# A change to a kernel

A Trainium2 kernel in raw Bass. Each change is traced through the code before it is run; then its result is given, and at the end why.

## The inputs

From the reference program:

~~~python
kernel_name = 'mk_flamingo_gated_d4_seqx_r8_c6f1cf'
~~~

The reference program's inputs, by name, type and shape:

~~~text
x: float32 [4, 256, 128]
ctx_1024: float32 [4, 256, 128]
mask_BxSxS2_bk0: bool [4, 256, 256]
g_xattn: float32 [4]
g_ffn: float32 [4]
L0_xattn_Wq: float32 [128, 128]
L0_xattn_Wk: float32 [128, 128]
L0_xattn_Wv: float32 [128, 128]
L0_xattn_Wo: float32 [128, 128]
L0_ffn_W_Q: float32 [128, 128]
L0_ffn_W_K: float32 [128, 128]
L0_ffn_W_O: float32 [128, 128]
L0_ffn_W_inv: float32 [128, 128]
L0_ffn_V_fwd: float32 [8, 128, 64]
L0_ffn_W_fwd: float32 [8, 128, 64]
L0_ffn_U_fwd: float32 [8, 128, 64]
L0_ffn_b_fwd: float32 [8, 128]
L0_ffn_V_inv: float32 [8, 128, 64]
L0_ffn_W_inv_exp: float32 [8, 128, 64]
L0_ffn_U_inv: float32 [8, 128, 64]
L0_ffn_b_inv: float32 [8, 128]
L0_ffn_router_w1: float32 [128, 128]
L0_ffn_router_b1: float32 [128]
L0_ffn_router_w2: float32 [8, 128]
L0_ffn_router_b2: float32 [8]
L0_ffn_alpha_bi: float32 []
L0_ffn_expert_bias: float32 [8]
L1_xattn_Wq: float32 [1024, 128]
L1_xattn_Wkv: float32 [2048, 128]
L1_xattn_Wo: float32 [128, 1024]
L1_xattn_nbias: float32 [1]
L1_ffn_centroids: float32 [8, 128]
L1_ffn_gamma: float32 [8, 128]
L1_ffn_beta: float32 [8, 128]
L1_ffn_W1: float32 [8, 512, 128]
L1_ffn_b1: float32 [8, 512]
L1_ffn_W2: float32 [8, 128, 512]
L1_ffn_b2: float32 [8, 128]
L2_ffn_kernel: float32 [128, 128]
L2_ffn_bias: float32 [128]
L2_ffn_a: float32 [128, 16]
L2_ffn_b: float32 [16, 128]
L3_xattn_ln_l_w: float32 [128]
L3_xattn_ln_l_b: float32 [128]
L3_xattn_ln_c_w: float32 [128]
L3_xattn_ln_c_b: float32 [128]
L3_xattn_Wq: float32 [128, 1024]
L3_xattn_Wkv: float32 [128, 2048]
L3_xattn_Wo: float32 [1024, 128]
L3_xattn_bo: float32 [128]
L3_ffn_gate_w: float32 [8, 128]
L3_ffn_gate_k: float32 [8, 128, 512]
L3_ffn_up_k: float32 [8, 128, 512]
L3_ffn_down_k: float32 [8, 512, 128]
L3_ffn_sh_gate: float32 [128, 256]
L3_ffn_sh_up: float32 [128, 256]
L3_ffn_sh_down: float32 [256, 128]
~~~

## The kernel

This version passes the check below. Parts that the changes do not touch are left out, as marked.

~~~python
from contextlib import ExitStack
import numpy as np
import concourse.bass as bass
from concourse import mybir
F32 = mybir.dt.float32
F32R = mybir.dt.float32r
U8 = mybir.dt.uint8
ALU = mybir.AluOpType
ACT = mybir.ActivationFunctionType
AX = mybir.AxisListType
P = 128
B, S, D = 4, 256, 128
# ... lines 13 to 15 left out
HALF = 512
# ... lines 17 to 22 left out
NQ = 4
# ... lines 24 to 52 left out
        self.eng, self.sem = eng, sem
# ... lines 54 to 74 left out
        self.sem, self.per, self.passes = sem, per, passes
    def at(self, call, i, k):
        return i * self.per + (call * self.per * self.passes + k)
def build(nc, x, ctx_tok, ctx_t, mask, small, wa0, wf0, wb1, wf1, wa2, wb3, wf3, out):
    stack = ExitStack()
    with stack:
        def sb(name, shape, dt=F32):
            return stack.enter_context(nc.sbuf_tensor(name, shape, dt))
        def sem(name):
            return stack.enter_context(nc.semaphore(name))
# ... lines 85 to 108 left out
        RB1, RA2, CAP = 0, NQ * W_B, NQ * W_B + NG * W_A
        cap = raw_b[:, CAP:CAP + B * 2 * S].rearrange("p (b k q) -> p b k q", b=B, k=2)
        NWF, NWR = 8192, 9472
        wf = sb("work", [P, NWF])
# ... lines 113 to 117 left out
        ps = stack.enter_context(nc.psum_tensor("banks", [P, 8, HALF], F32))
        def bank(i, n=1):
            return ps[:, i, :] if n == 1 else ps[:, i:i + n, :].rearrange("p a b -> p (a b)")
# ... lines 121 to 146 left out
        def norm_dve_tokens(dve, order, n, src, dst):
# ... lines 148 to 155 left out
            nc.vector.tensor_scalar(ve[:, :], mv[:, :, 1], EPS, None, ALU.add).then_inc(s_ve, 1)
# ... lines 157 to 160 left out
            order.step(nc.vector.tensor_scalar(rt[:, :], rt[:, :], -0.5, 1.5, ALU.mult, ALU.add))
# ... lines 162 to 168 left out
        def norm_pe(pe, n, m):
            for h in range(2):
                for t in range(4 * h, 4 * h + 4):
                    pe.wait_ge(s_xn, NT * n + t + 1)
                    last = nc.tensor.transpose(ps[:, 6 + h, (t % 4) * P:(t % 4 + 1) * P], xn[:, t, :], ident)
                last.then_inc(s_xt, 1)
        def norm_act(act, m, w=None, b=None):
            for h in range(2):
# ... lines 177 to 180 left out
                else:
                    ins = nc.scalar.activation(half(xf, h), bank(6 + h), ACT.Identity, bias=b, scale=w)
# ... lines 183 to 188 left out
        def back_pe(pe):
            for h in range(2):
                for t in range(4):
                    last = nc.tensor.transpose(ps[:, 6 + h, t * P:(t + 1) * P],
                                               out_t[:, (4 * h + t) * P:(4 * h + t + 1) * P], ident)
                last.then_inc(s_rt, 1)
        def tokens_pe(src, w):
            for h in range(2):
                for t in range(4):
                    last = nc.tensor.matmul(ps[:, 6 + h, t * P:(t + 1) * P],
                                            src[:, (4 * h + t) * P:(4 * h + t + 1) * P], w, start=True, stop=True)
                last.then_inc(s_rt, 1)
        def back_dve(dve, order, r, n, signal=None):
            for h in range(2):
                dve.wait_ge(s_rt, 2 * r + h + 1)
                t = res[:, 4 * h:4 * h + 4, :].rearrange("p t d -> p (t d)")
                ins = nc.vector.scalar_tensor_tensor(out=t, in0=bank(6 + h), scalar=gate[:, n:n + 1], in1=t,
                                                     op0=ALU.mult, op1=ALU.add)
# ... lines 207 to 212 left out
        A = signals("a", NG, w=2, q=4, hi=4, y=4, km=8, v=2, mx=16, red=16, m2=2, mt=2, yf=2, s=8, p=8, pv=8,
# ... lines 214 to 229 left out
        def small_passes(eng, slot):
            with eng.Fori(0, NG - 1) as i:
# ... lines 232 to 235 left out
        def small_pe(pe, c, m):
            def at(i, name, k):
                pe.wait_ge(A[name].sem, A[name].at(c, i, k))
# ... lines 239 to 245 left out
            def maxima(i, x, n):
# ... lines 247 to 251 left out
                for j in range(j0, j0 + 2):
                    last = nc.tensor.matmul(ps[:, 6 + n % 2, (j % 2) * S:(j % 2 + 1) * S],
# ... lines 254 to 256 left out
            def maxima_back(i, x):
                at(i, "m2", x + 1)
                for t in range(4):
                    last = nc.tensor.transpose(ps[:, 5, t * P:(t + 1) * P],
                                               a_m2[:, 4 * (x % 2) + t, :, :].rearrange("p j c -> p (j c)"), ident)
                last.then_inc(A["mt"].sem, 1)
            def scores(x, u):
                b, kb = 2 * (x % 2) + u // 2, u % 2
                for j in range(GH):
                    last = nc.tensor.matmul(ps[:, 2 * (u % 2) + j // 2, (j % 2) * S:(j % 2 + 1) * S],
# ... lines 267 to 269 left out
            def values(i, x, u):
# ... lines 271 to 273 left out
                for j in range(GH):
                    last = nc.tensor.matmul(ps[BLK * j:BLK * (j + 1), 4, (u // 2) * S:(u // 2 + 1) * S],
# ... lines 276 to 278 left out
            def sums_back(i, x):
                at(i, "raw", x + 1)
                for t in range(4 * (x % 2), 4 * (x % 2) + 4):
                    last = nc.tensor.transpose(ps[:, 5, (t % 4) * P:(t % 4 + 1) * P],
# ... lines 283 to 323 left out
        def small_act(act, c):
# ... lines 325 to 330 left out
            def at(i, name, k):
                act.wait_ge(A[name].sem, A[name].at(c, i, k))
            def high(i, x, k, used=True):
                at(i, "q", 2 * x + k + 1)
                if used:
                    at(i, "y", 2 * (x - 1) + k + 1)
                nc.scalar.activation(half(a_hi, k), bank(5), ACT.Copy).then_inc(A["hi"].sem, 1)
            def value_tiles(i, x):
                t = slice(4 * (x % 2), 4 * (x % 2) + 4)
                nc.scalar.activation(a_vg[:, t, :, 0:DH8],
                                     vsrc[:, t, bass.ds((i + x // 2) * BLK, BLK)].rearrange("p t (j d) -> p t j d", j=GH),
                                     ACT.Copy).then_inc(A["v"].sem, 1)
            def slot(i, x, projecting, maxing):
                for u in range(4):
                    if projecting and u in (1, 3):
                        high(i, x + 2, u // 2)
# ... lines 347 to 349 left out
                    nc.scalar.activation(a_p[u % 2], bank(2 * (u % 2), 2), ACT.Exp,
                                         scale=float(1.0 / np.sqrt(np.float32(DH8)))).then_inc(A["p"].sem, 1)
                at(i, "pv", 4 * x + 4)
                nc.scalar.activation(half(a_raw, x % 2), bank(4), ACT.Copy).then_inc(A["raw"].sem, 1)
                if projecting:
                    value_tiles(i, x + 2)
            act.wait_ge(s_ainit, c + 1)
            for x in range(2):
                value_tiles(0, x)
            for x in range(2):
                for k in range(2):
                    high(0, x, k, used=x == 1)
# ... lines 362 to 372 left out
        def small_dve(dve, order, c, raw, r0):
            def at(i, name, k):
                dve.wait_ge(A[name].sem, A[name].at(c, i, k))
            def stack(i, x, k):
                at(i, "hi", 2 * x + k + 1)
                nc.vector.scalar_tensor_tensor(out=half((a_y, a_ky)[k], x % 2), in0=half(a_hi, k).bitcast(F32),
                                               scalar=col(("lo_q", "lo_k")[k]), in1=bank(5),
                                               op0=ALU.mult, op1=ALU.add).then_inc(A["y"].sem, 1)
            def masked_keys(i, x, heads=range(GH)):
                at(i, "y", 2 * x + 2)
                for j in heads:
                    nc.vector.tensor_scalar(half(a_km[j], x % 2), half(a_ky, x % 2).bitcast(F32), col("one_rows"),
                                            col("head", j, 1), ALU.add, ALU.mult).then_inc(A["km"].sem, 1)
# ... lines 386 to 398 left out
            def queries(i, x):
                at(i, "mt", x + 1)
                nc.vector.tensor_tensor(half(a_yf, x % 2), bank(5), half(a_y, x % 2).bitcast(F32), ALU.add)\
# ... lines 402 to 446 left out
            with dve.Fori(0, NG - 1) as i:
# ... lines 448 to 453 left out
        def small_out_pe(pe):
            pe.wait_ge(A["att"].sem, A["att"].at(0, NG, 0))
            for h in range(2):
                for t in range(4 * h, 4 * h + 4):
                    last = nc.tensor.transpose(ps[:, h, (t % 4) * P:(t % 4 + 1) * P], a_att[:, t, :], ident)
# ... lines 459 to 465 left out
        W = signals("w", NQ, w=2, qk=8, eh=12, el=12, vp=4, va=4, s=8, y=8, p=8, ps=8, pv=8, pvc=4, dn=4,
# ... lines 467 to 472 left out
        w_p = [wf[:, 2048 + 1024 * k:3072 + 1024 * k] for k in range(3)]
        w_ps = [wf[:, 5120 + 512 * k:5632 + 512 * k] for k in range(2)]
        w_pv, w_at, w_rec = wf[:, 6144:6656], wf[:, 6656:7168], wf[:, 7168:7424]
        w_den, w_ones = wf[:, 7680:7936], wf[:, 7936:7968]
        def wide_passes(eng, body):
            with eng.Fori(0, NQ - 1) as i:
                body(i, True)
            body(NQ - 1, False)
        def wide_pe(pe, c, m, raw, r0):
            def at(i, name, k):
                pe.wait_ge(W[name].sem, W[name].at(c, i, k))
            def project(i, k):
                p, h = k // 2 % 2, k % 2
                at(i, "w", 2 * (k // 4) + 2)
                for n in range(2):
# ... lines 488 to 491 left out
                    mm3(bank(6 + n), w, src).then_inc(W["qk"].sem, 1)
            def value_tiles(n):
                for t in range(2):
                    tile = slice((2 * (n % 4) + t) * P, (2 * (n % 4) + t + 1) * P)
                    last = mm3(ps[:, 6 + n % 2, t * QW:(t + 1) * QW], (ch[:, tile], cl[:, tile]),
                               [v[:, 2 * QW:3 * QW] for v in w_w])
                last.then_inc(W["vp"].sem, 1)
            def scores(i, g):
# ... lines 500 to 503 left out
                    at(i, "y", g - 1)
                for h in range(2):
                    for kb in range(2):
                        keys = slice(b * S + kb * P, b * S + (kb + 1) * P)
                        last = mm3(ps[:, 2 * (g % 2) + h, kb * S:(kb + 1) * S], [t[:, keys] for t in w_k[h]],
                                   [t[:, b * S:(b + 1) * S] for t in w_q])
                last.then_inc(W["s"].sem, 1)
            def values(i, g):
                b, p = g % 4, g // 4
                at(i, "p", g + 1)
                if g == 0:
                    at(i, "va", 4)
                elif g % 2 == 0:
                    at(i, "pvc", g // 2)
                for kb in range(2):
                    for h in range(2):
                        last = nc.tensor.matmul(ps[DH * h:DH * (h + 1), 4, (b % 2) * S:(b % 2 + 1) * S],
                                                w_v[:, 2 * b + kb, (2 * p + h) * DH:(2 * p + h + 1) * DH],
                                                w_p[g % 3][:, (2 * h + kb) * S:(2 * h + kb + 1) * S],
                                                start=kb == 0, stop=kb == 1)
                last.then_inc(W["pv"].sem, 1)
            def denominators(i, k):
                if k:
                    at(i, "at", k)
                at(i, "ps", 2 * k + 2)
                for h in range(2):
                    for b in range(2):
                        r = BLK * (2 * h + b)
                        last = nc.tensor.matmul(ps[r:r + BLK, 5, 0:S], w_ones, w_ps[b][:, h * S:(h + 1) * S],
                                                start=True, stop=True)
                last.then_inc(W["dn"].sem, 1)
            def spread(i, k):
                at(i, "rec", k + 1)
                for b in range(2):
                    last = nc.tensor.matmul(ps[:, 5, b * S:(b + 1) * S], col("spread", b * P, P), w_rec,
                                            start=True, stop=True)
                last.then_inc(W["rb"].sem, 1)
            def output(i, k):
                at(i, "at", k + 1)
                wo = raw[:, bass.ds(i * W_B + (r0 + 3 * QW + (k // 2) * P), P)]
                for t in range(4):
                    last = nc.tensor.matmul(ps[:, 6, t * P:(t + 1) * P], w_at[:, t * P:(t + 1) * P], wo,
                                            start=True, stop=True)
                last.then_inc(W["o"].sem, 1)
            def body(i, ahead):
                for g in range(8):
                    k = g // 2
                    values(i, g)
                    if g + 2 < 8 or ahead:
                        scores(i, g + 2)
                    if g % 2 == 0:
                        if k >= 1:
                            spread(i, k - 1)
                        if k < 2 or ahead:
                            at(i, "acc", (0, 0, 1, 2)[k])
                            if k == 0:
                                at(i, "va", 4)
                            if k == 1:
                                at(i, "el", 7)
                            project(i, k + 2)
                        if g == 6 and ahead:
                            at(i, "el", 16)
                            value_tiles(4)
                    else:
                        denominators(i, k)
                        if k == 3 and ahead:
                            at(i, "el", 18)
                            value_tiles(5)
                        if k == 1:
                            at(i, "el", 10)
                        elif k == 2:
                            at(i, "acc", 1)
                            if ahead:
                                at(i, "el", 13)
                        elif k == 3:
                            at(i, "acc", 2)
                            if ahead:
                                at(i, "va", 5)
                        if k >= 1:
                            output(i, k - 1)
# ... lines 584 to 593 stand in the diff
            project(0, 0)
            for n in range(4):
                if n < 2:
                    at(0, "el", (1, 3)[n])
                else:
                    at(0, "va", n - 1)
                value_tiles(n)
            at(0, "va", 4)
            project(0, 1)
            pe.wait_ge(s_winit, c + 1)
            scores(0, 0)
            scores(0, 1)
            at(0, "el", 6)
            wide_passes(pe, body)
        def wide_act(act, c, func, bias):
            def at(i, name, k):
                act.wait_ge(W[name].sem, W[name].at(c, i, k))
            def high(i, k):
                h = k % 2
                if k >= 2:
                    at(i, "s", 2 * k - 2)
                at(i, "qk", 2 * k + 1)
                nc.scalar.activation(half(w_q[0], h), bank(6), ACT.Copy).then_inc(W["eh"].sem, 1)
                at(i, "qk", 2 * k + 2)
                for j in range(2):
                    rows = slice(DH * j, DH * (j + 1))
                    nc.scalar.activation(half(w_k[j][0], h)[rows, :], ps[rows, 7, :], ACT.Copy)\
                        .then_inc(W["eh"].sem, 1)
            def sums(i, k):
                at(i, "pv", 2 * k + 2)
                if k:
                    at(i, "at", k)
                nc.scalar.activation(w_pv, bank(4), ACT.Copy).then_inc(W["pvc"].sem, 1)
            def value_tiles(i, n):
                if n >= 4:
                    at(i, "pv", 6 if n < 6 else 8)
                at(i, "vp", n + 1)
# ... lines 631 to 656 stand in the diff
            for j in range(2):
                rows = slice(DH * (1 - j), DH * (2 - j))
                for t in w_k[j]:
                    nc.gpsimd.memset(t[rows, :].bitcast(F32), 0.0).then_inc(s_wcl, 1)
                pool.wait_ge(s_wcl, 4 * c + 2 * (j + 1))
            nc.gpsimd.memset(w_ones, 1.0).then_inc(s_winit, 1)
            pool.wait_ge(s_winit, c + 1)
        def wide_pool(pool, c):
            with pool.Fori(0, NQ) as i:
                for g in range(8):
                    pool.wait_ge(W["p"].sem, W["p"].at(c, i, g + 1))
                    if g >= 2:
                        pool.wait_ge(W["dn"].sem, W["dn"].at(c, i, g // 2))
                    v = w_p[g % 3].rearrange("p (h k q) -> p h k q", h=2, k=2)
                    nc.gpsimd.tensor_tensor(w_ps[g % 2].rearrange("p (h q) -> p h q", h=2), v[:, :, 0, :],
                                            v[:, :, 1, :], ALU.add).then_inc(W["ps"].sem, 1)
        def wide_weights(dve, c, i, raw, r0):
            qkv = raw[:, bass.ds(i * W_B + r0, 3 * QW)]
            nc.vector.tensor_copy(w_w[0], qkv).then_inc(W["w"].sem, 1)
            dve.wait_ge(W["w"].sem, W["w"].at(c, i, 1))
            nc.vector.tensor_tensor(w_w[1], qkv, w_w[0].bitcast(F32), ALU.subtract).then_inc(W["w"].sem, 1)
        def wide_dve(dve, order, c, raw, r0):
            def at(i, name, k):
                dve.wait_ge(W[name].sem, W[name].at(c, i, k))
            def low(i, k):
                h = k % 2
                at(i, "eh", 3 * k + 1)
                nc.vector.tensor_tensor(half(w_q[1], h), bank(6), half(w_q[0], h).bitcast(F32), ALU.subtract)\
                    .then_inc(W["el"].sem, 1)
                at(i, "eh", 3 * k + 3)
                for j in range(2):
                    rows = slice(DH * j, DH * (j + 1))
                    nc.vector.tensor_tensor(half(w_k[j][1], h)[rows, :], ps[rows, 7, :],
                                            half(w_k[j][0], h)[rows, :].bitcast(F32), ALU.subtract)\
                        .then_inc(W["el"].sem, 1)
            def bound(i, g):
                at(i, "s", g + 1)
                if g >= 3:
                    at(i, "ps", g - 2 if g < 8 else g - 1)
                v = w_p[g % 8 % 3].rearrange("p (h c) -> p h c", h=2)
                s = ps[:, 2 * (g % 2):2 * (g % 2) + 2, :]
                if c == 0:
                    ins = nc.vector.scalar_tensor_tensor(
                        out=v, in0=s, scalar=w_floor, op0=ALU.max, op1=ALU.min,
                        in1=cap[:, g % 4, :, :].rearrange("p k q -> p (k q)").unsqueeze(1).to_broadcast((P, 2, HALF)))
                else:
                    ins = nc.vector.tensor_scalar(v, s, -8.0 * CLIP, 8.0 * CLIP, ALU.max, ALU.min)
                ins.then_inc(W["y"].sem, 1)
            def reciprocal(i, k):
                at(i, "dn", k + 1)
                if c == 0:
                    order.step(nc.vector.tensor_scalar(w_den, ps[:, 5, 0:S], IEPS, None, ALU.add))
                    nc.vector.reciprocal(w_rec, w_den).then_inc(W["rec"].sem, 1)
                else:
                    nc.vector.reciprocal(w_rec, ps[:, 5, 0:S]).then_inc(W["rec"].sem, 1)
            def normalise(i, k):
                at(i, "rb", k + 1)
                at(i, "pvc", k + 1)
                nc.vector.tensor_tensor(w_at, w_pv, bank(5), ALU.mult).then_inc(W["at"].sem, 1)
            def add(i, k):
                at(i, "o", k + 1)
                at(i, "acc", k)
                h = k % 2
                r = xn[:, 4 * h:4 * h + 4, :].rearrange("p t d -> p (t d)")
                nc.vector.tensor_tensor(r, r, bank(6), ALU.add).then_inc(W["acc"].sem, 1)
            def body(i, ahead):
                for k in range(4):
                    if k < 3 or ahead:
                        bound(i, 2 * k + 2)
                    if k:
                        normalise(i, k - 1)
                    if k < 2 or ahead:
                        low(i, k + 2)
                    if k < 3 or ahead:
                        bound(i, 2 * k + 3)
                    if k == 1 and ahead:
                        at(i, "qk", 8)
                        wide_weights(dve, c, i + 1, raw, r0)
                    reciprocal(i, k)
                    if k:
                        add(i, k - 1)
                normalise(i, 3)
                add(i, 3)
            low(0, 0)
            low(0, 1)
            bound(0, 0)
            bound(0, 1)
            per = 4 if c == 0 else 0
            with dve.Fori(0, NQ - 1) as i:
                order.loop(i, per)
                body(i, True)
            order.end(NQ - 1)
            body(NQ - 1, False)
        def tokens_in(dve, order, n, src):
            for h in range(2):
                r = res[:, 4 * h:4 * h + 4, :].rearrange("p t d -> p (t d)")
                s = src[:, 4 * h:4 * h + 4, :].rearrange("p t d -> p (t d)")
                order.done(nc.vector.scalar_tensor_tensor(out=r, in0=s, scalar=gate[:, n:n + 1], in1=r,
                                                          op0=ALU.mult, op1=ALU.add))
            order.wait()
        def pick_max(order, oh, s, t1, m):
# ... lines 758 to 762 left out
            order.step(nc.vector.tensor_tensor(t1, t1, iota, ALU.add))
            order.step(nc.vector.tensor_reduce(m2col, t1, AX.X, ALU.min))
            order.step(nc.vector.tensor_tensor(oh, t1, m2col.unsqueeze(2).to_broadcast((P, NT, E)), ALU.is_equal))
        def split_stack(order, w, at, last=False):
# ... lines 767 to 781 left out
        def softmax_dve(dve, order, n):
# ... lines 783 to 785 left out
            order.step(nc.vector.tensor_reduce(rcol, ex, AX.X, ALU.add))
            order.step(nc.vector.reciprocal(rcol, rcol))
            order.step(nc.vector.tensor_tensor(ex, ex, rcol.unsqueeze(2).to_broadcast((P, NT, E)), ALU.mult))
        def softmax_act(act, n, scale=1.0):
            act.wait_ge(s_lx, n + 1)
            nc.scalar.activation(ex, lg, ACT.Exp, scale=scale).then_inc(s_le, 1)
        def logits_pe(src, w, k):
            for t in range(NT):
                last = nc.tensor.matmul(ps[:, k, t * E:(t + 1) * E], src[:, t * P:(t + 1) * P], w, start=True, stop=True)
            last.then_inc(s_lg, 1)
        def stack_pe(pe, n):
            pe.wait_ge(s_st, n + 1)
            for t in range(NT):
                last = nc.tensor.transpose(ps[0:BLK, 6 + t // 4, (t % 4) * P:(t % 4 + 1) * P], stk[:, t, :], ident)
            last.then_inc(s_sk, 1)
        def stack_act(act, n, wt):
            act.wait_ge(s_sk, n + 1)
            nc.scalar.activation(wt[0:BLK, :], ps[0:BLK, 6:8, :].rearrange("p a b -> p (a b)"), ACT.Copy).then_inc(s_wt, 1)
        F = signals("f0", NKT, w=8, x=4, yw=4, xs=4, z=4, u=4, acc=4)
        s_fp, s_fh, s_fl, s_fc, s_fb, s_fo = [sem("f0_" + n) for n in ("product", "high", "low", "sums_split", "bias", "whole")]
# ... lines 806 to 820 left out
        def f0_pe(pe, m):
# ... lines 822 to 840 left out
            with pe.Fori(0, NKT) as i:
                def at(name, k):
                    pe.wait_ge(F[name].sem, F[name].at(0, i, k))
# ... lines 844 to 871 left out
        def f0_act(act):
            for j, (_, _, dst) in enumerate(f_steps):
                act.wait_ge(s_fp, j + 1)
                if dst is None:
                    ins = nc.scalar.activation(f_h[j - 4], bank(2 * (j % 3), 2), ACT.Gelu, bias=col("rb1"))
# ... lines 877 to 882 left out
            with act.Fori(0, NKT) as i:
# ... lines 884 to 887 left out
        def f0_dve(dve, order):
# ... lines 889 to 893 left out
            for b in range(B):
                order.done(nc.vector.tensor_tensor_scan(f_cum[:, b * S:(b + 1) * S], f_ones, xf[:, b * S:(b + 1) * S],
                                                        0.0, ALU.mult, ALU.add))
# ... lines 897 to 903 left out
            for br in range(2):
                dve.wait_ge(s_lg, br + 1)
                src = ps[:, 6 + br, 0:NT * E].rearrange("p (t e) -> p t e", t=NT)
                order.step(nc.vector.tensor_tensor(lg, src, col("rb2").unsqueeze(1).to_broadcast((P, NT, E)), ALU.add))
                order.step(nc.vector.tensor_tensor(lg, lg, col("ebias").unsqueeze(1).to_broadcast((P, NT, E)), ALU.add))
# ... lines 909 to 918 left out
            with dve.Fori(0, NKT) as i:
                order.loop(i, 4)
                def at(name, k):
                    dve.wait_ge(F[name].sem, F[name].at(0, i, k))
                def weights(br):
                    at("yw", 0)
                    at("u", 0)
                    base = i * (2 * W_F0) + (RF0 + br * W_F0)
                    vw = raw_a[:, bass.ds(base, 2 * P)]
                    nc.vector.tensor_copy(f_vw[br][0], vw).then_inc(F["w"].sem, 1)
                    nc.vector.tensor_copy(f_u[br], raw_a[:, bass.ds(base + 2 * P, P)]).then_inc(F["w"].sem, 1)
                    nc.vector.tensor_copy(f_sel[br], raw_a[:, bass.ds(base + 3 * P, P)]).then_inc(F["w"].sem, 1)
                    at("w", 4 * br + 1)
                    nc.vector.tensor_tensor(f_vw[br][1], vw, f_vw[br][0].bitcast(F32), ALU.subtract)\
                        .then_inc(F["w"].sem, 1)
# ... lines 934 to 940 left out
                def add(n):
                    h = n % 2
                    at("u", n + 1)
                    at("acc", max(0, n - 1))
                    nc.vector.tensor_tensor(half(out_t, h), half(out_t, h), bank(6 + h), ALU.add)\
                        .then_inc(F["acc"].sem, 1)
                weights(0)
                weights(1)
                weigh(0)
                weigh(1)
                for n in range(4):
                    add(n)
# ... lines 953 to 957 left out
            nc.vector.tensor_tensor(out_t[:, :], out_t[:, :], bank(6, 2), ALU.add).then_inc(s_fo, 1)
        G = signals("f1", E // 2, w=10, up=16, a=16, al=16, dn=16, cb=2, cc=2, t=4, acc=4)
# ... lines 960 to 970 left out
        def passes(eng, body):
            with eng.Fori(0, PASSES - 1) as i:
                body(i, False)
            body(PASSES - 1, True)
        def f1_pe(pe, m):
# ... lines 976 to 978 left out
            for e in range(E):
                for f in range(NF):
                    last = nc.tensor.matmul(ps[:, 4, e * NF + f:e * NF + f + 1],
# ... lines 982 to 988 left out
            def up(i, n):
# ... lines 990 to 993 left out
                mm3(ps[:, (0, 1, 2, 7)[n % 4], :], [v[:, f * P:(f + 1) * P] for v in g_w[s % 2]],
                    (half(xh, h), half(xl, h))).then_inc(G["up"].sem, 1)
            def body(i, last_pass):
                def at(name, k):
                    pe.wait_ge(G[name].sem, G[name].at(0, i, k))
                def down(n):
                    s, h, f = n // 8, n // 4 % 2, n % 4
                    at("al", n + 1)
                    if f == 0:
                        at("t", max(0, 2 * (s - 1) + h + 1) if s else 0)
                    last = mm3(bank(3 + h), [v[:, 512 + f * P:512 + (f + 1) * P] for v in g_w[s]], g_a[n % 4],
                               start=f == 0, stop=f == NF - 1)
                    last.then_inc(G["dn"].sem, 1)
                for n in range(16):
                    if n + 2 < 16 or not last_pass:
                        up(i, n + 2)
                    if n % 8 == 3:
                        s = n // 8
                        at("cc", s)
                        for h in range(2):
                            last = nc.tensor.matmul(bank(5 + h), g_sel[s], half(g_wt, h), start=True, stop=True)
                        last.then_inc(G["cb"].sem, 1)
                    down(n)
            up(0, 0)
            up(0, 1)
            passes(pe, body)
            pe.wait_ge(G["acc"].sem, G["acc"].at(0, PASSES, 0))
            back_pe(pe)
        def f1_act(act):
            softmax_act(act, 2, scale=-1.0)
            stack_act(act, 1, g_wt)
            act.wait_ge(s_gi, 1)
            def body(i, last_pass):
                def at(name, k):
                    act.wait_ge(G[name].sem, G[name].at(0, i, k))
                for n in range(16):
                    s, f = n // 8, n % 4
                    at("up", n + 1)
                    at("al", max(0, n - 3))
                    at("dn", max(0, n - 3))
                    b, hidden = g_b1[s][:, f:f + 1], bank((0, 1, 2, 7)[n % 4])
                    nc.scalar.activation(g_af[n % 4], hidden, ACT.Relu, bias=b).then_inc(s_act, 1)
                    nc.scalar.activation(g_a[n % 4][0], hidden, ACT.Relu, bias=b).then_inc(G["a"].sem, 1)
                    if n % 8 == 3:
                        at("cb", s + 1)
                        at("t", 2 * s)
                        nc.scalar.activation(g_cw, bank(5, 2), ACT.Copy).then_inc(G["cc"].sem, 1)
            passes(act, body)
        def f1_pool(pool):
            pool.wait_ge(s_gi, 1)
            def body(i, last_pass):
                for n in range(4):
                    h = n % 2
                    pool.wait_ge(G["t"].sem, G["t"].at(0, i, n + 1))
                    pool.wait_ge(G["acc"].sem, G["acc"].at(0, i, max(0, n - 1)))
                    nc.gpsimd.tensor_tensor(half(out_t, h), half(out_t, h), g_t[h], ALU.add).then_inc(G["acc"].sem, 1)
            passes(pool, body)
        def f1_dve(dve, order):
            dve.wait_ge(s_lg, 3)
            order.step(nc.vector.tensor_copy(lg, ps[:, 5, 0:NT * E].rearrange("p (t e) -> p t e", t=NT)))
# ... lines 1054 to 1056 left out
            order.step(nc.vector.tensor_scalar(ex, ex, 1.0, None, ALU.add))
# ... lines 1058 to 1063 left out
            order.step(nc.vector.tensor_copy(g_shift, ps[:, 4, 0:E * NF]))
            nc.vector.memset(out_t[:, :], 0.0).then_inc(s_gi, 1)
            def piece(i, s, k):
# ... lines 1067 to 1073 left out
                elif k == 1:
                    ins = nc.vector.tensor_copy(hi[:, 512:1024], w2)
                elif k == 2:
# ... lines 1077 to 1079 left out
                elif k == 3:
                    dve.wait_ge(G["w"].sem, G["w"].at(0, i, 5 * s + 2))
                    ins = nc.vector.tensor_tensor(lo[:, 512:1024], w2, hi[:, 512:1024].bitcast(F32), ALU.subtract)
                else:
                    nc.vector.tensor_tensor(g_b1[s], g_shift[:, bass.ds(i * (2 * NF) + s * NF, NF)], expert("b1", NF), ALU.add)
# ... lines 1085 to 1088 left out
            def body(i, last_pass):
                def at(name, k):
                    dve.wait_ge(G[name].sem, G[name].at(0, i, k))
                for n in range(16):
                    s, h, f = n // 8, n // 4 % 2, n % 4
                    at("a", n + 1)
                    at("dn", max(0, n - 3))
                    nc.vector.tensor_tensor(g_a[n % 4][1], g_af[n % 4], g_a[n % 4][0].bitcast(F32), ALU.subtract)\
                        .then_inc(G["al"].sem, 1)
                    if n % 8 == 1 or (n % 8 == 5):
                        q = (n - 5) // 4
                        if n > 1:
                            weigh(dve, i, q)
                    if 2 <= n % 8 <= 6 and not (s == 1 and last_pass):
                        k = n % 8 - 2
                        if k == 0:
                            at("dn", 8 * s)
                            at("cb", s)
                        if s == 0:
                            piece(i, 1, k)
                        else:
                            piece(i + 1, 0, k)
                weigh(dve, i, 3)
            def weigh(dve, i, q):
                s, h = q // 2, q % 2
                dve.wait_ge(G["dn"].sem, G["dn"].at(0, i, 4 * q + 4))
# ... lines 1115 to 1117 left out
                nc.vector.scalar_tensor_tensor(out=g_t[h], in0=bank(3 + h), scalar=b2, in1=half(g_cw, h),
                                               op0=ALU.add, op1=ALU.mult).then_inc(G["t"].sem, 1)
            passes(dve, body)
        q_s = [sb(f"quant_{n}", [P, 1]) for n in ("max", "all", "scale", "inverse")]
# ... lines 1122 to 1126 left out
        def quant_pe(pe):
            nc.tensor.matmul(ps[:, 4, 0:D], col("lora_a"), col("lora_b"), start=True, stop=True).then_inc(s_ql, 1)
        def quant_dve_max(dve):
            nc.vector.tensor_reduce(q_s[0][:, :], col("quant_w"), AX.X, ALU.max, apply_absolute_value=True).then_inc(s_qm, 1)
        def quant_dve(dve, order):
            dve.wait_ge(s_qa, 1)
            dve.wait_ge(s_ql, 1)
            scale, inv, w = q_s[2][:, :], q_s[3][:, :], q_w[:, :]
            order.step(nc.vector.tensor_scalar(scale, q_s[1][:, :], 1.0 / 7.0, None, ALU.mult))
            order.step(nc.vector.reciprocal(inv, scale))
            order.step(nc.vector.tensor_scalar(w, col("quant_w"), inv, None, ALU.mult))
            order.step(nc.vector.tensor_scalar(w, w, ROUND, None, ALU.add))
            order.step(nc.vector.tensor_scalar(w, w, -ROUND, 7.0, ALU.add, ALU.min))
            order.step(nc.vector.tensor_scalar(w, w, -8.0, scale, ALU.max, ALU.mult))
            nc.vector.tensor_tensor(w, w, ps[:, 4, 0:D], ALU.add).then_inc(s_qw, 1)
        K = signals("f3", E // 2, w=10, gu=16, sg=16, a=16, ah=16, al=16, dn=16, cb=2, cc=2, t=4, acc=4)
# ... lines 1143 to 1153 left out
        def f3_pe(pe, m):
# ... lines 1155 to 1171 left out
            def body(i, last_pass, shared):
                steps = SHARED if shared else FULL
                def at(name, k):
                    pe.wait_ge(K[name].sem, K[name].at(0, i, k))
                def down(n):
                    s, h, f, nf = steps[n]
                    at("al", n + 1)
                    if f == 0:
                        at("t", 2 * (s - 1) + h + 1 if s else 0)
                    c0 = (2 * nf + f) * P
                    mm3(bank(4 + h), [v[:, c0:c0 + P] for v in k_w[s]], k_a[n % 2], start=f == 0, stop=f == nf - 1)\
                        .then_inc(K["dn"].sem, 1)
                for n in range(len(steps)):
                    if n + 2 < len(steps) or not shared:
                        up(i, n + 2, shared or (last_pass and n + 2 >= 16))
                    if n % 8 == 3 and not shared:
                        s = n // 8
                        at("cc", s)
                        for h in range(2):
                            last = nc.tensor.matmul(bank(6 + h), k_sel[s], half(k_wt, h), start=True, stop=True)
                        last.then_inc(K["cb"].sem, 1)
                    down(n)
            up(0, 0)
            up(0, 1)
            with pe.Fori(0, PASSES - 1) as i:
                body(i, False, False)
            body(PASSES - 1, True, False)
            body(PASSES, True, True)
            pe.wait_ge(K["acc"].sem, K["acc"].at(0, PASSES, 2))
            back_pe(pe)
        def f3_act(act):
            softmax_act(act, 3)
            stack_act(act, 2, k_wt)
            def body(i, shared):
                steps = SHARED if shared else FULL
                def at(name, k):
                    act.wait_ge(K[name].sem, K[name].at(0, i, k))
                def high(n):
                    at("a", n + 1)
                    at("dn", max(0, n - 1))
                    nc.scalar.activation(k_a[n % 2][0], k_af[n % 2], ACT.Copy).then_inc(K["ah"].sem, 1)
                for n in range(len(steps)):
                    at("gu", n + 1)
                    at("a", max(0, n - 1))
                    nc.scalar.activation(k_sg[n % 2], bank(n % 2), ACT.Silu).then_inc(K["sg"].sem, 1)
                    if n >= 1:
                        high(n - 1)
                    if n % 8 == 4 and not shared:
                        s = n // 8
                        at("cb", s + 1)
                        at("t", 2 * s)
                        nc.scalar.activation(k_cw, bank(6, 2), ACT.Copy).then_inc(K["cc"].sem, 1)
                high(len(steps) - 1)
            with act.Fori(0, PASSES - 1) as i:
                body(i, False)
            body(PASSES - 1, False)
            body(PASSES, True)
        def f3_pool(pool):
            pool.wait_ge(s_wt, 3)
            def body(i, count):
                for n in range(count):
                    h = n % 2
                    pool.wait_ge(K["t"].sem, K["t"].at(0, i, n + 1))
                    pool.wait_ge(K["acc"].sem, K["acc"].at(0, i, max(0, n - 1)))
                    nc.gpsimd.tensor_tensor(half(out_t, h), half(out_t, h), k_t[h], ALU.add).then_inc(K["acc"].sem, 1)
            with pool.Fori(0, PASSES) as i:
                body(i, 4)
            body(PASSES, 2)
        def f3_dve(dve, order):
            dve.wait_ge(s_lg, 4)
            order.step(nc.vector.tensor_copy(lg, ps[:, 5, 0:NT * E].rearrange("p (t e) -> p t e", t=NT)))
            softmax_dve(dve, order, 3)
            pick_max(order, oh, ex, t1, mcol)
            order.step(nc.vector.scalar_tensor_tensor(out=lg.rearrange("p t e -> p (t e)"), in0=oh.rearrange("p t e -> p (t e)"),
                                                      scalar=-2.0, in1=ex.rearrange("p t e -> p (t e)"),
                                                      op0=ALU.mult, op1=ALU.add))
            pick_max(order, oh2, lg, t1, mcol)
            order.step(nc.vector.tensor_tensor(oh, oh, oh2, ALU.add))
# ... lines 1250 to 1254 left out
            def piece(i, s, k):
# ... lines 1256 to 1260 left out
                elif k < 4:
# ... lines 1262 to 1268 left out
            def body(i, last_pass, shared):
                steps = SHARED if shared else FULL
                def at(name, k):
                    dve.wait_ge(K[name].sem, K[name].at(0, i, k))
                def low(n):
                    at("ah", n + 1)
                    at("dn", max(0, n - 1))
                    nc.vector.tensor_tensor(k_a[n % 2][1], k_af[n % 2], k_a[n % 2][0].bitcast(F32), ALU.subtract)\
                        .then_inc(K["al"].sem, 1)
                def weigh(q):
                    h = q % 2
                    at("dn", (2 if shared else 4) * (q + 1))
# ... lines 1281 to 1287 left out
                for n in range(len(steps)):
# ... lines 1289 to 1294 left out
                    if not shared:
# ... lines 1296 to 1298 left out
                        if 2 <= n % 8 <= 6:
                            k = n % 8 - 2
                            if k == 0:
                                at("dn", 8 * s)
# ... lines 1303 to 1305 left out
                            elif not last_pass:
                                piece(i + 1, 0, k)
                            elif k < 2:
# ... lines 1309 to 1316 left out
                    elif n == 3:
# ... lines 1318 to 1320 left out
            with dve.Fori(0, PASSES - 1) as i:
                body(i, False, False)
            body(PASSES - 1, True, False)
            body(PASSES, True, True)
# ... lines 1325 to 1330 left out
        def _(sp):
# ... lines 1332 to 1339 left out
            load(raw_b[:, RB1:RB1 + NQ * W_B], wb1, "b1")
# ... lines 1341 to 1346 left out
            load(raw_a[:, RB3:RB3 + NQ * W_B], wb3, "b3")
            sp.wait_ge(W["acc"].sem, W["acc"].at(0, NQ, 0))
# ... lines 1349 to 1400 left out
        def _(dve):
# ... lines 1402 to 1415 left out
            order.step(nc.vector.tensor_scalar(flat_cap, mask_u8[:, :], -BIG, BIG, ALU.mult, ALU.add))
            order.step(nc.vector.tensor_scalar(flat_cap, flat_cap, w_floor, None, ALU.add))
# ... lines 1418 to 1428 left out
            dve.wait_ge(W["acc"].sem, W["acc"].at(0, NQ, 0))
# ... lines 1430 to 1445 left out
            for h in range(2):
                dve.wait_ge(s_rt, 2 * 3 + h + 1)
                r = xn[:, 4 * h:4 * h + 4, :]
                order.done(nc.vector.tensor_tensor(r, bank(6 + h).rearrange("p (t d) -> p t d", t=4),
                                                   col("quant_bias").unsqueeze(1).to_broadcast((P, 4, D)), ALU.add))
# ... lines 1451 to 1461 left out
            dve.wait_ge(W["acc"].sem, W["acc"].at(1, NQ, 0))
# ... lines 1463 to 1468 left out
        def _(pe):
# ... lines 1470 to 1472 left out
            for t in range(NT):
                last = nc.tensor.matmul(ps[:, t // 4, (t % 4) * P:(t % 4 + 1) * P], out_t[:, t * P:(t + 1) * P],
# ... lines 1475 to 1522 left out
def layout(v):
# ... lines 1524 to 1526 left out
        at, width = SMALL[name]
# ... lines 1528 to 1576 left out
    def wide(wq_t, wk_t, wv_t, wo):
        a = np.zeros((P, NQ, W_B), f)
        for q in range(NQ):
# ... lines 1580 to 1582 left out
        return a.reshape(P, NQ * W_B)
    w = NQ * QW
# ... lines 1585 to 1612 left out
~~~

## The check

Each version is built for the chip and then run in the instruction-level simulator with its race detector on. The run must end, and the outputs must be finite and agree with the reference within bounds. A version can fail by a data race, a semaphore race, a deadlock, NaN or inf, wrong values, a read of memory that it has not written, or a refusal by the build. The simulator fills memory that was never written with NaN and refuses most reads of bytes that still belong to an earlier tile. The race detector takes semaphore waits and drains, with what follows from them, as order. Queue order serves between TensorE's matmuls and transposes, except in the row-tile case below; on another engine it does not order a compute instruction's write after an earlier compute instruction's read, whatever the distance. It also counts as data races, when nothing orders them, two engines on one PSUM bank and 32-partition quadrant, reads included; two matmuls from different row tiles of one tiling mode into one bank and quadrant; and two Pool instructions in which different Q7 cores both read or both write the same 16 partitions, the cores being counted from each operand's start partition. A wait on an engine's compute instruction covers its earlier compute instructions. Most reads of SBUF or PSUM bytes last written under another tensor's name are refused, padding included.

## Change 1, to the kernel above

~~~diff
--- before.py
+++ after.py
@@ -584,10 +584,10 @@
                 at(i, "acc", 3)
                 if ahead:
                     value_tiles(6)
+                    at(i, "va", 6)
+                    value_tiles(7)
                 spread(i, 3)
                 if ahead:
-                    at(i, "va", 6)
-                    value_tiles(7)
                     at(i, "va", 7)
                 output(i, 3)
             pe.wait_ge(s_xs, 2 * m + 2)
@@ -631,26 +631,34 @@
                 m = n % 4
                 nc.scalar.activation(w_v[:, 2 * m:2 * m + 2, :].rearrange("p t c -> p (t c)"),
                                      bank(6 + n % 2), ACT.Copy).then_inc(W["va"].sem, 1)
+            def weights(i, g):
+                at(i, "y", g + 1)
+                p = w_p[g % 8 % 3]
+                nc.scalar.activation(p, p, func, bias=bias, scale=0.125).then_inc(W["p"].sem, 1)
             def body(i, ahead):
-                for g in range(8):
+                high(i, 2)
+                for g in range(2, 8):
                     k = g // 2
-                    at(i, "y", g + 1)
-                    nc.scalar.activation(w_p[g % 3], w_p[g % 3], func, bias=bias, scale=0.125)\
-                        .then_inc(W["p"].sem, 1)
-                    if g % 2 == 0 and k >= 1:
+                    weights(i, g)
+                    if g % 2 == 0:
                         sums(i, k - 1)
-                    if g % 2 == 1 and (k < 2 or ahead):
+                    elif k < 2 or ahead:
                         high(i, k + 2)
                 if ahead:
                     value_tiles(i, 4)
                 sums(i, 3)
                 if ahead:
-                    for n in range(5, 8):
-                        value_tiles(i, n)
+                    weights(i, 8)
+                    value_tiles(i, 5)
+                    weights(i, 9)
+                    value_tiles(i, 6)
+                    value_tiles(i, 7)
             high(0, 0)
             for n in range(4):
                 value_tiles(0, n)
             high(0, 1)
+            weights(0, 0)
+            weights(0, 1)
             wide_passes(act, body)
         def wide_pool_init(pool, c, n):
             pool.wait_ge(s_pow, n + 1)
~~~

### Trace

1. The diff, hunk by hunk.
 - PE tail of `body`: `at(i, "va", 6)` and `value_tiles(7)` (bank 7, semaphore vp) move ahead of `spread(i, 3)` (bank 5). `at(i, "va", 7)` stays before `output(i, 3)` (bank 6).
 - ACT `weights(i, g)`: new helper, waits y, rewrites `w_p[g % 8 % 3]` in place, increments p.
 - ACT `body`: starts with `high(i, 2)` and runs g = 2..7. With `ahead`, `weights(i, 8)` comes after `sums(i, 3)` and `weights(i, 9)` after value tile 5.
 - ACT prologue: `weights(0, 0)` and `weights(0, 1)` are added after `high(0, 1)`.

2. Counts of p and y. Both have 8 per pass. The prologue gives p 1 and 2. Pass 0 gives 3..8 for g = 2..7, then 9 and 10 for g = 8 and 9, and pass 1 continues with 11. Over the last pass (i = 3) g = 2..7 gives 27..32, which is NQ * 8 = 32. `weights(i, 8)` waits y at 8i + 9, which `bound(i, 8)` increments, and both use slot 8 % 8 % 3 = 0. For g = 9 both use slot 1. The counts and slots agree.

3. ACT order of the other work. In the old body, high k = 2 came after g = 1 and high 3 after g = 3. Now high 2 comes first in the body, after g = 1 from the prologue or the previous tail, and `elif k < 2 or ahead` gives high 3 at g = 3, high 4 at g = 5 and high 5 at g = 7. Sums 0, 1 and 2 fall at g = 2, 4 and 6. The eh and pvc sequences are unchanged.

4. Is `w_p[0]` free when `bound(i, 8)` writes it early? Its last users are those of g = 6. The DVE waits `at(i, "s", 9)`, which follows `values(i, 6)` on PE, and ps `g - 1` = 7, which is Pool's read for g = 6. For g = 9, slot 1 was used by g = 7: s 10 follows `values(i, 7)`, and ps is 8. These waits are untouched. The ACT rewrite follows y. Slots are safe.

5. Can the new ACT waits close a cycle? Take pass 0.
 - `weights(0, 8)` needs y 9. That needs s 9 (PE at g = 6, waiting y 7) and ps 7 (p 7, dn 3). All come from work before the ACT tail.
 - `value_tiles(0, 5)` needs vp 6. PE issues it after `denominators(0, 3)` (at 3, ps 8) and el 18. The at 3 comes from `normalise(0, 2)`, needing rb 3 and pvc 3. The el 18 needs eh 18, from high 5, which ACT has already passed.
 - `weights(0, 9)` needs y 10, which needs s 10 and ps 8; PE issues `scores(0, 9)` right after `values(0, 7)`, and the DVE reaches `bound(0, 9)` after `low(0, 5)`. Neither needs va 6.
 - PE then waits acc 2 and va 5 (tile 4, ahead of y 9 on ACT), issues output 2, and waits acc 3 from `add(0, 2)`. Tile 6 gives vp 7. The wait va 6 is met by ACT tile 5. Tile 7 gives vp 8, spread 3 needs rec 4, and va 7 comes from ACT tile 6, after y 10.
 No wait points back at its own result, so no deadlock is found here.

6. Does `value_tiles(7)` overwrite a live bank 7? The last contents are value tile 5, read by ACT with va 6, and PE waits va 6 directly before. Its `w_w` operands are rewritten only by the next pass's `wide_weights`, which waits qk 8 of that pass, on PE after these matmuls. The ACT writes into `w_v` keep their waits: pv 6 for tiles 4 and 5, pv 8 for 6 and 7. These close.

7. What did the late position of g = 8 supply to others that wait on p? PE `values(i + 1, 0)` also waits va 4 of its own pass, which is the eighth va count, so it still follows tile 7. Pool remains:
 `pool.wait_ge(W["p"].sem, W["p"].at(c, i, g + 1))`
 `if g >= 2:` followed by the dn wait.
 For g = 0 and g = 1 Pool has only the p wait, then writes `w_ps[g % 2]`.

8. Who reads `w_ps[0]` last in pass 0? `denominators(0, 3)` runs on PE at g = 7, waits at 3 and ps 8, and for b in 0, 1 reads `w_ps[b]`. It increments dn to 4. Pool's pass 1, g = 0 writes `w_ps[0]` after p 9. Is dn 4 behind p 9?
 - Before the change, ACT had passed tiles 5, 6 and 7 before g = 8. Tile 5's vp 6 comes from PE matmuls issued after `denominators(0, 3)`. The Trainium skill's TensorE page states that matmuls start and complete in program order, so vp 6 carried the finished denominators and p 9 carried it on.
 - After the change, ACT before p 9 has waited vp 5 (PE at g = 6, before denominators 3), pv 8 (`values(0, 7)`, before denominators 3), at 3, and y 9.

9. Does y 9 bring dn 4 by another route? `bound(0, 8)` is the first DVE instruction of k = 3, waiting s 9 and ps 7. The DVE's preceding `reciprocal(0, 2)` carries dn 3 and its `add(0, 1)` carries o 2. `reciprocal(0, 3)`, which waits dn 4, comes after `bound(0, 9)`. Normalise 2 gives at 3 and waits rb 3, from a spread at g = 6. High 5's qk 12 is also issued at g = 6. Every route ends on PE before `denominators(0, 3)`.

10. Does Pool's own history help? Its g = 6 and g = 7 wait dn 3. Its g = 7 produces the ps 8 that denominators 3 needs, so PE can only start that read after Pool's last old write, while Pool goes straight to g = 0 once p 9 is present. `pool.Fori(0, NQ)` contains no wait besides these. The PE read and the Pool write of `w_ps[0]` are therefore unordered at every pass boundary.

11. And `w_ps[1]` at g = 1? It waits p 10, from `weights(0, 9)`, which follows `value_tiles(0, 5)` on ACT and thus vp 6, behind denominators 3. That one closes, as does g = 2, which waits dn of its own pass. Only slot 0 loses its order.

12. Weighing. The counts agree, the waits form no cycle, and bank 7, `w_v` and `w_p` stay guarded. Moving g = 8 ahead of value tile 5 removed the only path from dn 4 to Pool's write of `w_ps[0]`. A detector that works from waits should report it at the first pass boundary of the first wide layer, whatever the timing. Wrong denominators are possible too, but they would be a consequence of the same race. The forecast is a data race on `w_ps[0]` between Pool's `tensor_tensor` and the PE's `denominators(i, 3)`.

Verdict before the run: it fails with a data race (chance of passing: 4 in 100).

### Result

The version failed with a data race.

~~~text
RaceCondition: Single-core race (core 0)
WRITE(work) without proper synchronization with prior op READ(work) which is PE instruction #987, but this WRITE is only synchronized with PE instructions through #974.
Prior Instruction I-5090 :  PE Matmult wait:S[w_ps]>=R[PE_tmp_5068] out=[dt.float32@banks_set+2560:[[4096, 32], [1, 256]]] in=[dt.float32@work_set+5120:[[8192, 128], [1, 256]], dt.float32@work_set+7936:[[8192, 128], [1, 32]]] start_tensor_calc=True stop_tensor_calc=True tile_size=(128, 32) tile_position=(0, 0) 
Current Instruction I-107 :  PL TensorTensor wait:S[w_p]>=R[Pool_tmp_104] out=[dt.float32@work_set+5120:[[8192, 128], [1, 512]]] in=[dt.float32@work_set+2048:[[8192, 128], [512, 2], [1, 256]], dt.float32@work_set+2304:[[8192, 128], [512, 2], [1, 256]]] op=AluOpType.add  update:S[w_ps]++1
~~~

## Trying a fix

Steps 8 to 10 found this fault. PE #987, reading `work` at 5120 with `w_ones` at 7936 into bank 5, is the `denominators` matmul for h = 0, b = 0; Pool's I-107 rewrites `w_ps[0]`, ordered only through PE #974. Pool needs the previous pass's dn 4.

~~~diff
--- before.py
+++ after.py
@@ -674,6 +674,5 @@
                 for g in range(8):
                     pool.wait_ge(W["p"].sem, W["p"].at(c, i, g + 1))
-                    if g >= 2:
-                        pool.wait_ge(W["dn"].sem, W["dn"].at(c, i, g // 2))
+                    pool.wait_ge(W["dn"].sem, W["dn"].at(c, i, g // 2))
                     v = w_p[g % 3].rearrange("p (h k q) -> p h k q", h=2, k=2)
                     nc.gpsimd.tensor_tensor(w_ps[g % 2].rearrange("p (h q) -> p h q", h=2), v[:, :, 0, :],
~~~

For g = 0 and 1 the wait now asks for 16c + 4i, every dn of earlier passes and calls, so both slots are free before Pool writes. No cycle arises: `denominators(i, 3)` needs only ps 8, which Pool has already given. PE gives the later dn counts in order. Banks 4 and 5 stay guarded by `output(i, 3)`, which waits at 4. The remaining risk is a second loss of order from the change in left-out lines. Chance of passing: 94 in 100.

The patched version passed the check.

The run confirms that the dn wait closes the reported race and that no second fault shows in the simulator; the patched version was not run on a chip. It is a cure. "needs only ps 8" is false: `if k:` `at(i, "at", k)` adds at 3, which never waits for Pool's next write. A dn wait before `weights(i, 8)` on ACT would likely also serve.

## Why change 1 failed

A buffer that another engine reads may be rewritten only behind an order, made by waits and drains directly or through other engines, that carries its last read. Pool's own guard, `if g >= 2:`, skipped that at the start of each pass, so p had to carry it. Before the change ACT raised p 9 only after value tile 5, whose vp 6 follows the read on PE.

A chip is exposed too: the Trainium skill's overview says the engines run in parallel, ordered only by semaphores, so Pool may overwrite sums PE is still reading (not run).

The trace in hindsight. The forecast was right. Steps 8 to 10 decided it and hold. Step 5's "waiting y 7" rests partly on left-out lines: `at(i, "y", g - 1)` is printed, but its condition is not. The result settles that step 9 missed no other ordering route for the reported pair. The early stop leaves the absence of deadlock in the failing version untested; only the patched version ran to a pass. That the first wide layer and first pass boundary report it stays likely, since the message names neither.

To carry over. When work that signals a third engine is moved earlier on its queue, list the waits it used to follow and check whether the third engine's buffer reuse relied on one of them, especially where its own guard skips the first trips of each pass, as `if g >= 2:` does.
